# A change to a kernel

A Trainium2 kernel in raw Bass. Each change is traced through the code before it is run; then its result is given, and at the end why.

## The inputs

The reference program's inputs, by name, type and shape:

~~~text
L0_attn_x: float32 [4, 512, 128]
L0_attn_w_qkv: float32 [128, 384]
L0_attn_w_proj: float32 [128, 128]
L0_ffn_Wg: float32 [8, 128, 128]
L0_ffn_Wu: float32 [8, 128, 128]
L0_ffn_Wd: float32 [8, 128, 128]
L0_ffn_Wr: float32 [128, 8]
L0_ffn_temperature: float32 [1]
L1_attn_Wq: float32 [128, 128]
L1_attn_bq: float32 [128]
L1_attn_Wk: float32 [128, 128]
L1_attn_bk: float32 [128]
L1_attn_Wv: float32 [128, 128]
L1_attn_bv: float32 [128]
L1_attn_Wo: float32 [128, 128]
L1_attn_bo: float32 [128]
L1_ffn_router_w: float32 [32, 128]
L1_ffn_router_bias: float32 [32]
L1_ffn_gate_w: float32 [32, 128, 128]
L1_ffn_up_w: float32 [32, 128, 128]
L1_ffn_down_w: float32 [32, 128, 128]
L1_ffn_sgate_w: float32 [512, 128]
L1_ffn_sup_w: float32 [512, 128]
L1_ffn_sdown_w: float32 [128, 512]
~~~

## The kernel

This version passes the check below. Parts that the changes do not touch are left out, as marked.

~~~python
import math
from contextlib import ExitStack
import numpy as np
import concourse.bass as bass
from concourse import mybir
F32 = mybir.dt.float32
F32R = mybir.dt.float32r
U32 = mybir.dt.uint32
I32 = mybir.dt.int32
ALU = mybir.AluOpType
ACT = mybir.ActivationFunctionType
AX = mybir.AxisListType.X
P = 128
# ... lines 14 to 16 left out
        self.inc = sem, step
# ... lines 18 to 21 left out
def build(nc, a, out):
    B, S, D = a["x"].shape
    T = B * S
    NT = T // P
    TB = S // P
    GW = 4 * P
    NG = T // GW
    PE, DVE, SCL, POOL, SP = nc.tensor, nc.vector, nc.scalar, nc.gpsimd, nc.sync
    with ExitStack() as ctx:
        def sb(name, shape, dt=F32, scope=ctx):
            return scope.enter_context(nc.sbuf_tensor(name, shape, dt))
        def signal(name, step=1):
            return Signal(ctx.enter_context(nc.semaphore(name)), step)
        banks = ctx.enter_context(nc.psum_tensor("banks", [P, 8, 512], F32))
        bank = [banks[:, n, :] for n in range(8)]
        x = sb("x", [P, NT, D])
        ROW = D + 12
        rows_x = sb("rows_x", [P, NT, ROW])
        xn = rows_x[:, :, 0:D]
        xnT = sb("xnT", [P, T])
        ident = sb("ident", [P, P])
        ident2 = sb("ident2", [P, 64])
        headmask = sb("headmask", [P, 16])
        blockones = sb("blockones", [P, P])
        iota_e = sb("iota_e", [P, 32])
        mhalf = sb("mhalf", [P, NT])
        ones, before = sb("ones", [P, P]), sb("before", [P, P])
        upto = sb("upto", [32, 64])
        steps128 = sb("steps128", [32, 16])
        own, spare = sb("own", [P, 1]), sb("spare", [P, P])
        zeros = sb("zeros", [P, ROW])
        off_center, primed = sb("off_center", [P, 1]), sb("primed", [P, 1])
        stats = sb("stats", [P, NT, 6])
        mv = sb("mv", [P, NT, 2])
        rstd = sb("rstd", [P, NT])
        x_loaded = [signal(f"x_loaded{g}", 16) for g in range(NG)]
# ... lines 58 to 66 left out
        def load_small(name, shape, src):
            t = sb(name, shape)
# ... lines 69 to 71 left out
        Wr0, temp = sb("Wr0", [D, 8]), sb("temp", [P, 1])
# ... lines 73 to 82 left out
        def constants():
# ... lines 84 to 96 left out
            POOL.iota(rows_x[:, :, D + 4:D + 8], pattern=[[4 * P, NT], [1, 4]], base=0, channel_multiplier=4,
# ... lines 98 to 132 left out
        def PO(instruction):
            instruction.then_inc(*pool_chain.inc)
            links["pool"] += 1
            POOL.wait_ge(*pool_chain(links["pool"]))
        def keep_busy(n, b):
            for _ in range(n):
                PE.matmul(b[:, 0:3 * D], ident[:, :], wqkv[:, :], start=True, stop=True)
        def keep_warm(n, b):
            for _ in range(n):
# ... lines 142 to 147 stand in the diff
            def statistics(self, g, ready):
                ts = range(4 * g, 4 * g + 4)
                DVE.wait_ge(*ready)
                for t in ts:
                    last = DVE.bn_stats(out=stats[:, t, :], in_=x[:, t, :])
                DV(last)
                for t in ts:
                    last = DVE.bn_aggr(out=mv[:, t, :], in_=stats[:, t, :])
                DV(last)
                DVE.tensor_scalar(rstd[:, 4 * g:4 * g + 4], mv[:, 4 * g:4 * g + 4, 1], 1e-5, None, ALU.add).then_inc(*var_ready.inc)
            def power(self, g):
                r = rstd[:, 4 * g:4 * g + 4]
                POOL.wait_ge(*var_ready(self.first + g + 1))
                POOL.tensor_tensor(r, r, mhalf[:, 4 * g:4 * g + 4], ALU.pow).then_inc(*rstd_ready.inc)
            def normalise(self, g):
                DVE.wait_ge(*rstd_ready(self.first + g + 1))
                if self.first:
# ... lines 165 to 170 stand in the diff
                if self.turn[g]:
                    PE.wait_ge(*xT_ready(self.turn[g]))
                for t in range(4):
                    last = PE.transpose(bank[6][:, t * P:(t + 1) * P], xn[:, 4 * g + t, :], ident[:, :])
                last.then_inc(*xT_transposed.inc)
            def copy(self, g):
                SCL.wait_ge(*self.transposed(g))
                SCL.copy(xnT[:, g * GW:(g + 1) * GW], bank[6][:, :]).then_inc(*xT_ready.inc)
            def transposed(self, g):
                return xT_transposed(self.turn[g] + 1)
            def ready(self, g):
                return xT_ready(self.turn[g] + 1)
        norms = [Norm(NG * n) for n in range(4)] + [Norm(16, (16, 17, 19, 21)), Norm(20, (18, 20, 22, 23))]
        x_high, x_low = sb("x_high", [P, T], F32R), sb("x_low", [P, T], F32R)
        class Expert:
            def __init__(self, name, scope=ctx):
                self.w = sb(f"w{name}", [P, 3, P], F32, scope)
                self.high, self.low = (sb(f"w_{n}{name}", [P, 2, P], F32R, scope) for n in ("high", "low"))
        kept = [Expert(f"{n}") for n in range(4)]
        sg = [sb(f"sg{p}", [P, GW]) for p in range(2)]
        hT = [sb(f"hT{p}", [P, GW]) for p in range(2)]
        wtab = sb("wtab", [P, NT, 32])
# ... lines 193 to 200 left out
        r_home = sb("r_home", [P, 4, NT, 32])
        r = {n: r_home[:, i, :, :] for i, n in enumerate("abcd")}
        top = sb("top", [P, NT, 8])
        topi = sb("topi", [P, NT, 8], U32)
        topf = sb("topf", [P, NT, 8])
        red = {n: sb(f"red_{n}", [P, NT]) for n in ("a", "b", "c", "d")}
        class FFN0:
            E = 8
            PARTS = ((0, 1), (1, 2), (2, NG))
            @staticmethod
            def logits(g, norm):
                PE.wait_ge(*norm.ready(g))
                if g in (1, 2):
                    PE.wait_ge(*route_exp_in(g))
                for t in range(4 * g, 4 * g + 4):
                    last = PE.matmul(bank[7][:, 256 + t * 8:264 + t * 8], xnT[:, t * P:(t + 1) * P], Wr0[:, :], start=True, stop=True)
                last.then_inc(*logits_done.inc)
            @staticmethod
            def scalar_route(n):
                lo, hi = FFN0.PARTS[n]
                z, fb = (r[k][:, 4 * lo:4 * hi, 0:8] for k in "ad")
                SCL.wait_ge(*route_exp_in(n + 1))
                SCL.activation(z, z, ACT.Tanh, scale=0.5).then_inc(*route_exp_done.inc)
                SCL.wait_ge(*route_exp_done(3 * n + 1))
                SCL.activation(fb, z, ACT.Abs, scale=0.5, bias=off_center[:, 0:1]).then_inc(*route_exp_done.inc)
                SCL.wait_ge(*route_exp_done(3 * n + 2))
                SCL.activation(fb, fb, ACT.Tanh, scale=-1.0 / 0.6).then_inc(*route_exp_done.inc)
            @staticmethod
            def route(n):
                lo, hi = FFN0.PARTS[n]
                ids, N = slice(4 * lo, 4 * hi), 4 * (hi - lo)
# ... lines 232 to 238 left out
                yield "read"
# ... lines 240 to 244 left out
                yield "powers"
# ... lines 246 to 249 left out
                yield "cubes"
# ... lines 251 to 255 left out
                yield "zone"
# ... lines 257 to 260 left out
                yield "best"
# ... lines 262 to 267 left out
                yield "two"
# ... lines 269 to 273 left out
                yield "weights"
        NE, TOPK, SHARED = 32, 4, 4
        TILES = T * TOPK // P + NE - 1
        QUADS = (TILES + 3) // 4
        SLOT, GOAL_WEIGHT, WEIGHT = slice(D, D + TOPK), slice(D + TOPK, ROW), slice(D + 2 * TOPK, ROW)
# ... lines 279 to 285 left out
        class Routed:
            loaded, down_loaded = [signal(f"routed_loaded{p}", 16) for p in range(2)], signal("routed_down_loaded", 16)
            high_ready, low_ready = signal("routed_high_ready"), signal("routed_low_ready")
            high, low = sb("routed_high", [P, NE, 2 * P], F32R), sb("routed_low", [P, NE, 2 * P], F32R)
            down = sb("routed_down", [P, NE, P])
        routed = Routed()
        def parts_of(home):
            flat, taken = home[:, :, :].rearrange("p e c -> p (e c)").bitcast(F32), [0]
            def part(*shape):
                start = taken[0]
                taken[0] += math.prod(shape)
                piece = flat[:, start:taken[0]]
                return piece if len(shape) == 1 else piece.rearrange("p (a b) -> p a b", b=shape[1])
# ... lines 299 to 306 left out
        back_loaded = [signal(f"back_loaded{g}", 16) for g in range(NG)]
# ... lines 308 to 312 left out
        def product3(ps, expert, n, cols):
            PE.matmul(ps, expert.high[:, n, :], x_high[:, cols], start=True, stop=False)
            PE.matmul(ps, expert.high[:, n, :], x_low[:, cols], start=False, stop=False)
            return PE.matmul(ps, expert.low[:, n, :], x_high[:, cols], start=False, stop=True)
        class Sorted:
            def __init__(self, name, scope, norm, splits, steps, ins, outs, another):
                def own_sb(n, shape, dt=F32):
                    return sb(f"{n}_{name}", shape, dt, scope)
                self.own_sb, self.scope, self.norm, self.another = own_sb, scope, norm, another
                self.splits, self.first, self.steps, self.ins, self.outs = splits, steps, steps + 4 * SHARED, ins, outs
                self.expert_of, self.so_far = own_sb("expert_of", [P, NG, TOPK, 4]), own_sb("so_far", [P, NG + 1, NE])
                self.place, self.row_of = own_sb("place", [P, 4 * TOPK]), own_sb("row_of", [P, NG, 4 * TOPK], U32)
# ... lines 325 to 329 left out
                self.power, self.whole = own_sb("power", [P, 4, TOPK]), own_sb("whole", [P, 4, TOPK])
                self.table = own_sb("table", [1, 2, P], I32)
                self.expert_at, self.spare_at, self.valid = (own_sb(n, [P, P]) for n in ("expert_at", "spare_at", "valid"))
            VECTOR = ("variance", "normalised", "scores", "top", "hot", "counted", "weights", "rows")
            TABLES = ("count", "tiles", "table")
            SOON = dict(variance=0, normalised=1, transposes=2, copy=3, logits=3, split=4, scores=4, top=4, hot=5, counted=5,
                        exp=5, rank=5, weights=6, rows=6, low=7, count=7, tiles=8, table=9)
            SPREAD = dict(SOON, top=5, hot=6, counted=6, rank=6, weights=7, rows=7, low=9)
            def scalar_split(self, g):
                cols = slice(g * GW, (g + 1) * GW)
                SCL.wait_ge(*up_done(self.first // NG * (g + 1)))
                SCL.wait_ge(*self.norm.ready(g))
                SCL.copy(x_high[:, cols], xnT[:, cols]).then_inc(*x_high_ready.inc)
            def scalar_exp(self, g):
                SCL.wait_ge(*route_exp_in(self.ins + g + 1))
                SCL.activation(self.power[:, :, :], self.power[:, :, :], ACT.Tanh, scale=0.5).then_inc(*route_exp_done.inc)
            def pool_dispatch(self, g, power_after):
                POOL.wait_ge(*rows_ready(g + 1))
                for i in range(4 * TOPK):
                    if i == power_after and g < NG - 1:
                        self.norm.power(g + 1)
                    POOL.indirect_dma_start(sorted_rows, bass.IndirectOffsetOnAxis(self.row_of[:, g, i:i + 1], 0),
                                            rows_x[:, 4 * g + i % 4, :], None).then_inc(*dispatched.inc)
            def vector_group(self, g, updated):
# ... lines 354 to 360 stand in the diff
                DV(DVE.tensor_tensor(zg, bank[7][:, 0:P].rearrange("p (t e) -> p t e", e=NE),
                                     rbias[:, :].unsqueeze(1).broadcast_to([P, 4, NE]), ALU.add))
                for t in ts:
                    last = DVE.max(out=top[:, t, :], in_=z[:, t, :])
                DV(last)
                DVE.tensor_tensor(power, top[:, ids, 0:TOPK], top[:, ids, 0:1].broadcast_to([P, 4, TOPK]), ALU.subtract).then_inc(*route_exp_in.inc)
                yield "scores"
                for t in ts:
                    last = DVE.max_index(out=topi[:, t, :], in_max=top[:, t, :], in_values=z[:, t, :])
# ... lines 370 to 390 left out
                DV(DVE.tensor_scalar(whole, power, -1.0, 1.0, ALU.mult, ALU.add))
                DV(DVE.reciprocal(whole, whole))
                DV(DVE.scalar_tensor_tensor(out=power, in0=power, scalar=1.0, in1=whole, op0=ALU.add, op1=ALU.mult))
                DV(DVE.tensor_reduce(out=total, in_=power, axis=AX, op=ALU.add))
                DV(DVE.tensor_scalar(total, total, 1e-12, 2.0, ALU.max, ALU.mult))
                DV(DVE.reciprocal(total, total))
                DVE.tensor_tensor(rows_x[:, ids, WEIGHT], power, total.unsqueeze(2).broadcast_to([P, 4, TOPK]), ALU.mult)
                yield "weights"
# ... lines 399 to 406 left out
            def vector_low(self, g):
                cols = slice(g * GW, (g + 1) * GW)
                DVE.wait_ge(*x_high_ready(self.splits + g + 1))
                DVE.tensor_tensor(x_low[:, cols], xnT[:, cols], x_high[:, cols], ALU.subtract).then_inc(*sorted_low_ready.inc)
            def tensor_logits(self, g):
# ... lines 412 to 414 left out
                for t in range(4):
                    cols = slice((4 * g + t) * P, (4 * g + t + 1) * P)
# ... lines 417 to 464 left out
            def tensor_tables(self):
                PE.wait_ge(*rows_ready(NG))
                PE.matmul(bank[7][0:32, 0:1], self.so_far[:, NG, :], ones[:, 0:1], start=True, stop=True).then_inc(*count_mm.inc)
# ... lines 468 to 487 left out
            def vector_shared_add(self, g):
                xg = x[:, 4 * g:4 * g + 4, :]
                DVE.wait_ge(*down_done(self.first + 4 * g + 4))
                DVE.scalar_tensor_tensor(out=xg, in0=bank[4 + g % 2][:, :].rearrange("p (j d) -> p j d", d=D), scalar=0.5,
                                         in1=xg, op0=ALU.mult, op1=ALU.add).then_inc(*shared_added.inc)
            def tensor_gate_up(self, s, experts, loads):
                g, e = divmod(s - self.first, SHARED)
                q, cols = s % 2, slice(g * GW, (g + 1) * GW)
# ... lines 496 to 505 left out
            def tensor_down(self, s, experts):
                g, e = divmod(s - self.first, SHARED)
# ... lines 508 to 510 left out
                elif e == 0 and self.first:
                    PE.wait_ge(*scaled_done(self.first - 1 + g))
# ... lines 513 to 516 left out
            def tiles(self):
# ... lines 518 to 522 left out
                t_high, t_low = ([own_sb(f"t_{n}{p}", [P, GW], F32R) for p in range(2)] for n in ("high", "low"))
# ... lines 524 to 532 left out
                def sync_engine():
# ... lines 534 to 536 left out
                    SP.wait_ge(*dispatched(4 * TOPK * NG))
                    for q in range(QUADS):
# ... lines 539 to 546 left out
                        if q == 3 and self.another:
# ... lines 548 to 550 left out
                    for g in range(NG):
# ... lines 552 to 561 left out
                def scalar_engine():
                    def high(q):
# ... lines 564 to 566 left out
                        SCL.copy(t_high[q % 2][:, :], bank[q % 2][:, :]).then_inc(*t_high_ready.inc)
# ... lines 568 to 573 left out
                    def evict_hT(q):
# ... lines 575 to 578 left out
                        SCL.copy(hT[q % 2][:, :], bank[6][:, :]).then_inc(*hrT_ready.inc)
                    def weighted_y(q):
# ... lines 581 to 584 left out
                        for i in range(4):
                            cols = slice(i * P, (i + 1) * P)
# ... lines 587 to 599 left out
                def vector_engine():
# ... lines 601 to 605 left out
                    def goals(q):
                        rows, js = tile[q % 3], slice(4 * q, 4 * q + 4)
# ... lines 608 to 628 left out
                def tensor_engine():
                    PE.wait_ge(*table_ready(1))
                    PE.wait_ge(*shared_added(NG))
# ... lines 632 to 634 left out
                    def transposes(q):
                        PE.wait_ge(*tile_loaded[q % 3](4 * (q // 3) + 4))
                        if q > 1:
                            PE.wait_ge(*t_low_ready(q - 1))
                        for i in range(4):
                            last = PE.transpose(bank[q % 2][:, i * P:(i + 1) * P], tile[q % 3][:, i, 0:D], ident[:, :])
                        last.then_inc(*tT_mm.inc)
                    expert = {}
                    def gate_up_rows(q):
# ... lines 644 to 650 left out
                        for i in range(4):
                            ps, rows = pairs(q)[:, i, :], slice(i * P, (i + 1) * P)
                            w = bass.ds(expert[4 * q + i], 1)
                            PE.matmul(ps, t_high[q % 2][:, rows], routed.high[:, w, :].rearrange("p o c -> p (o c)"), start=True, stop=False)
                            PE.matmul(ps, t_high[q % 2][:, rows], routed.low[:, w, :].rearrange("p o c -> p (o c)"), start=False, stop=False)
# ... lines 656 to 693 left out
                self.paired, self.combined = ([s(g + 1) for g in range(NG)] for s in (pair_added, combined))
                for s in (mask_ready, rank_mm, rows_ready, shared_added, combined, sorted_low_ready, pair_added):
                    s.ends(NG)
                for s in (count_mm, tiles_ready, upto_mm, spread_ready, spread_mm, table_ready):
                    s.ends(1)
                dispatched.ends(4 * TOPK * NG)
# ... lines 700 to 731 left out
        def high_part(expert, i):
            SCL.wait_ge(*expert_loaded[i // 4](4))
            SCL.copy(expert.high[:, :, :], expert.w[:, 0:2, :]).then_inc(*w_high_ready.inc)
        def low_part(expert, i):
            POOL.wait_ge(*w_high_ready(i + 1))
            POOL.tensor_tensor(expert.low[:, :, :], expert.w[:, 0:2, :], expert.high[:, :, :], ALU.subtract).then_inc(*w_low_ready.inc)
        def ffn0(updated, outer, norm, srt=None, following=None):
            first = not x_high_ready.base
            inner = outer.enter_context(ExitStack())
            name = "01"[not first]
            experts = kept + [Expert(f"{n}_{name}", inner) for n in range(4, 12 if srt else 8)]
            ys = [sb(f"ys{p}_{name}", [P, GW], F32, inner) for p in range(2)]
            fresh = experts[0:8] if first else experts[4:12]
            known = 0 if first else 4
            rows, STEPS = FFN0.E, NG * FFN0.E
            steps = STEPS + (4 * SHARED if srt else 0)
# ... lines 748 to 753 stand in the diff
            def following_at(s, piece):
                return [g for g in range(NG - 1) if following and s == rows * (g + 1) + FOLLOWING[piece]]
            def add(engine, s):
                g = s // rows
                xg = x[:, 4 * g:4 * g + 4, :]
                engine.wait_ge(*scaled_done(s + 1))
                if s % rows:
                    engine.wait_ge(*added(s))
                engine.tensor_tensor(xg, ys[s % 2][:, :].rearrange("p (j d) -> p j d", d=D), xg, ALU.add).then_inc(*added.inc)
            def sync_engine():
                if not first:
                    SP.wait_ge(*updated[-1])
                load_experts(fresh[0:4], a["ffn0_w"][known:known + 4, :, :, :], 0)
                if first:
                    load_x(2)
                    load_x(3)
                load_experts(fresh[4:8], a["ffn0_w"][4:8, :, :, :] if first else a["ffn1_w"][0:4, :, :, :], 1)
                if srt:
                    for c in range(8):
                        SP.dma_start(routed.down[:, 4 * c:4 * c + 4, :], a["ffn1_w"][4 + 4 * c:8 + 4 * c, :, 2, :]
                                     .rearrange("e k n -> k e n")).then_inc(*routed.down_loaded.inc)
            def pool_engine():
                def low(g):
                    cols = slice(g * GW, (g + 1) * GW)
                    POOL.wait_ge(*x_high_ready(g + 1))
                    POOL.tensor_tensor(x_low[:, cols], xnT[:, cols], x_high[:, cols], ALU.subtract).then_inc(*x_low_ready.inc)
                norm.power(0)
# ... lines 781 to 801 stand in the diff
                        if following and s == rows * (g + 1) + 1:
                            following.power(g)
                if srt:
                    POOL.wait_ge(*zeroed(NE))
                    for g, transfers in enumerate((6, 4, 3, 0)):
                        srt.pool_dispatch(g, transfers)
# ... lines 808 to 813 stand in the diff
                if first:
                    high_part(fresh[0], 0)
                    high_part(fresh[1], 1)
                FFN0.scalar_route(0)
                norm.copy(1)
# ... lines 819 to 825 stand in the diff
                        SCL.wait_ge(*wtab_ready(g + 1))
                    SCL.wait_ge(*down_done(s + 1))
                    if s > 1:
                        SCL.wait_ge(*added(s - 1))
                    for j in range(4):
                        t = 4 * g + j
                        last = SCL.mul(ys[s % 2][:, j * P:(j + 1) * P], bank[4 + s % 2][:, j * P:(j + 1) * P], wtab[:, t, e:e + 1])
                    last.then_inc(*scaled_done.inc)
                for s in range(steps):
                    if s < STEPS:
                        SCL.wait_ge(*gate_done(s + 1))
                        if s > 1:
                            SCL.wait_ge(*hidden_done(s - 1))
# ... lines 839 to 848 stand in the diff
                        srt.norm.copy(g)
                    for g in groups_at(s, "split"):
                        srt.scalar_split(g)
                    for g in groups_at(s, "exp"):
# ... lines 853 to 860 stand in the diff
                def split(g):
                    cols = slice(g * GW, (g + 1) * GW)
                    DVE.wait_ge(*norm.ready(g))
                    DVE.tensor_copy(x_high[:, cols], xnT[:, cols]).then_inc(*x_high_ready.inc)
                def hidden(s):
                    DVE.wait_ge(*silu_done(s + 1))
                    DVE.wait_ge(*up_done(s + 1))
                    if s > 1:
                        DVE.wait_ge(*down_done(s - 1))
# ... lines 870 to 888 stand in the diff
                    if s < STEPS:
                        hidden(s)
                    else:
                        srt.vector_shared(s)
                        g, e = divmod(s - STEPS, SHARED)
                        if g and e == 0:
# ... lines 895 to 906 stand in the diff
                    for g in groups_at(s, "low"):
                        srt.vector_low(g)
                    for piece in Sorted.TABLES:
                        if NG - 1 in groups_at(s, piece):
                            next(tables)
                    if POOL_ADDS < s <= STEPS:
                        add(DVE, s - 1)
                    for g in groups_at(s, "variance"):
                        assert next(pieces[g]) == "variance"
# ... lines 916 to 922 stand in the diff
                def gate_up(s):
                    if s >= STEPS:
                        return srt.tensor_gate_up(s, experts[8:12], 4)
                    g, e = divmod(s, rows)
                    q, cols = s % 2, slice(g * GW, (g + 1) * GW)
                    if s > 1:
                        PE.wait_ge(*silu_done(s - 1))
                    if g == 0 and e >= known:
                        PE.wait_ge(*w_low_ready(e - known + 1))
# ... lines 932 to 947 left out
                if first:
# ... lines 949 to 952 left out
                keep_warm(2, bank[5])
                if first:
                    PE.wait_ge(*route_loaded(2))
                FFN0.logits(0, norm)
                norm.transposes(1)
                keep_warm(3, bank[5])
                tables = srt.tensor_tables() if srt else None
                gate_up(0)
# ... lines 961 to 970 stand in the diff
                        srt.norm.transposes(g)
                    for g in groups_at(s, "logits"):
                        srt.tensor_logits(g)
                    for g in groups_at(s, "rank"):
                        srt.tensor_rank(g)
                    for piece in Sorted.TABLES:
                        if NG - 1 in groups_at(s, piece):
                            next(tables)
# ... lines 979 to 987 left out
            stage_ends(2 * NG if srt else NG, steps, fresh_loads, 3 + (NG if srt else 0), 9 + (NG if srt else 0))
            x_low_ready.ends(NG)
# ... lines 990 to 996 left out
        HALF = [slice(0, 64), slice(64, P)]
# ... lines 998 to 1000 left out
        def attn0(updated, scope, norm):
            def own(name, shape):
                return sb(name, shape, F32, scope)
            in_high, in_low, in_down = (parts_of(home) for home in (routed.high, routed.low, routed.down))
            qT, kT = own("qT", [P, T]), in_high(T)
            v_sb = in_high(NT, D)
# ... lines 1007 to 1059 left out
            def item(i):
                k = PAIRS[i % NK]
                return i // NK, k, slice(32 * (k // 2), 32 * (k // 2) + 32)
# ... lines 1063 to 1070 left out
            def pool_engine():
                norm.power(NG - 1)
# ... lines 1073 to 1084 left out
                for c in range(8):
                    chunk = slice(4 * c, 4 * c + 4)
# ... lines 1087 to 1089 left out
                    POOL.tensor_copy(routed.high[:, chunk, :], routed.low[:, chunk, :].bitcast(F32)).then_inc(*routed.high_ready.inc)
                    POOL.wait_ge(*routed.high_ready(c + 1))
                    POOL.tensor_tensor(routed.low[:, chunk, :], routed.low[:, chunk, :].bitcast(F32), routed.high[:, chunk, :],
                                       ALU.subtract).then_inc(*routed.low_ready.inc)
            def sync_engine():
                SP.wait_ge(*W_ready(B))
                SP.wait_ge(*KB_ready(B))
                for c in range(8):
                    if c > 1:
                        SP.wait_ge(*routed.high_ready(c - 1))
                    SP.dma_start(routed.low[:, 4 * c:4 * c + 4, :].bitcast(F32),
                                 a["ffn1_w"][4 + 4 * c:8 + 4 * c, :, 0:2, :].rearrange("e k c n -> k e (c n)")).then_inc(*routed.loaded[c % 2].inc)
            def scalar_engine():
                SCL.wait_ge(*updated[-1])
                SCL.wait_ge(*smalls)
                for b in range(B):
                    if b == 2:
                        norm.copy(NG - 1)
                    cols = slice(b * S, (b + 1) * S)
                    SCL.wait_ge(*q_mm(b + 1))
                    SCL.mul(qT[:, cols], bank[3 * (b % 2)][:, :], HD ** -0.5).then_inc(*q_ready.inc)
                    SCL.wait_ge(*v_mm(b + 1))
                    SCL.copy(v_sb[:, b * TB:(b + 1) * TB, :], bank[3 * (b % 2) + 2][:, :].rearrange("p (j d) -> p j d", d=D)).then_inc(*v_ready.inc)
                def exp3(i):
                    b, k, _ = item(i)
                    SCL.wait_ge(*m3_ready(i + 1))
                    if i > 3:
                        SCL.wait_ge(*t3_mm(i - 3))
                    SCL.activation(E3[i % 4][:, :], bank[i % 4][:, :], ACT.Exp, bias=m3[:, b, k:k + 1],
                                   accum_out=s3[:, b, k:k + 1]).then_inc(*e3_ready.inc)
                def kernel2(n):
# ... lines 1121 to 1124 left out
                    elif step == 2 and b < B:
# ... lines 1126 to 1128 left out
                        SCL.copy(KT[:, :, :], pv(bank[6])).then_inc(*KT_ready.inc)
                def evict3(i):
                    if not by_dve(i):
# ... lines 1132 to 1134 left out
                        SCL.copy(E3T[i % 8], slot(i)[:, :]).then_inc(*t3_act.inc)
                def evict_yT(q):
                    SCL.wait_ge(*yT_mm(q + 1))
                    SCL.copy(yT[:, q, :], bank[4 + q % 2][:, 0:P]).then_inc(*yT_ready.inc)
# ... lines 1139 to 1162 left out
                def evict1(t):
                    for h in range(2):
# ... lines 1165 to 1167 left out
                        SCL.copy(E1T[t % 2][:, 4 * h:4 * h + 4, :],
                                 bank[3 + h][:, :].rearrange("p (k t) -> p k t", t=P)).then_inc(*t1_ready.inc)
                def evict_sv(t):
# ... lines 1171 to 1173 left out
                    SCL.copy(svT[t % 2][:, :], bank[6][:, 0:P]).then_inc(*svT_ready.inc)
                for n in range(NT + 3):
                    if n < NT:
                        exp1(n)
                    if 0 < n <= NT:
# ... lines 1179 to 1181 left out
            def vector_engine():
                DVE.wait_ge(*updated[-1])
# ... lines 1184 to 1188 left out
                def landmarks(b):
                    cols = slice(b * S, (b + 1) * S)
                    DVE.wait_ge(*q_ready(b + 1))
                    DVE.wait_ge(*k_ready(b + 1))
                    for src, lm in ((qT, qlm), (kT, klm)):
                        last = DVE.tensor_reduce(out=lm[:, b, :], in_=src[:, cols].rearrange("p (m r) -> p m r", r=R), axis=AX, op=ALU.add)
                    last.then_inc(*lm_sum.inc)
                    DVE.wait_ge(*lm_sum(b + 1))
                    for lm in (qlm, klm):
                        last = DVE.tensor_scalar(lm[:, b, :], lm[:, b, :], 1.0 / R, None, ALU.mult)
                    last.then_inc(*lm_ready.inc)
                    DVE.wait_ge(*lm_ready(b + 1))
                    DVE.tensor_tensor(QB[:, b, :].rearrange("p (h m) -> p h m", m=M),
                                      qlm[:, b, :].unsqueeze(1).broadcast_to([P, H, M]), hm, ALU.mult).then_inc(*QB_ready.inc)
                norm.statistics(NG - 1, updated[NG - 1])
                evict_k(0)
                norm.normalise(NG - 1)
                evict_k(1)
                for b in range(B):
                    landmarks(b)
                    if b + 2 < B:
                        evict_k(b + 2)
                DVE.wait_ge(*attn0_const(1))
                def max3(i):
                    b, k, _ = item(i)
                    DVE.wait_ge(*s3_mm(i + 1))
                    DVE.tensor_reduce(out=m3[:, b, k:k + 1], in_=bank[i % 4][:, :], axis=AX, op=ALU.max, negate=True).then_inc(*m3_ready.inc)
                def kernel2(n):
                    b, step = divmod(n, 4)
# ... lines 1218 to 1308 left out
                for n in range(NT + 4):
                    if n < NT:
                        softmax1(n)
                    if 1 < n <= NT + 1:
# ... lines 1313 to 1315 left out
            def tensor_engine():
                PE.wait_ge(*smalls)
                for b in range(B):
                    cols = slice(b * S, (b + 1) * S)
# ... lines 1320 to 1323 left out
                    if b == 2:
                        norm.transposes(NG - 1)
# ... lines 1326 to 1414 left out
                for n in range(6):
                    for b in range(B):
# ... lines 1417 to 1420 left out
                        times(b, A[b], slice(0, TC), AA_mm[b])
                    for b in range(B):
                        PE.wait_ge(*Q_ready[b](n + 1))
                        times(b, Q[b], slice(M if n == 5 else 0, TC), QQ_mm[b])
# ... lines 1425 to 1466 left out
                for n in range(NT + 4):
                    if n < NT:
                        scores1(n)
                    if 0 < n <= NT:
                        transpose1(n - 1)
                    if 1 < n <= NT + 1:
                        values1(n - 2)
                    if 2 < n <= NT + 2:
# ... lines 1475 to 1485 left out
            res_done.ends(NT)
            return done
        def attn1(earlier, outer, norm, srt):
            inner = outer.enter_context(ExitStack())
            def own(name, shape):
                return sb(name, shape, F32, inner)
# ... lines 1492 to 1506 left out
            LATE = dict(normalised=1, transposes=2, copy=2, logits=3, split=3, scores=3, top=4, hot=4, counted=4, exp=4, rank=5,
                        weights=5, rows=5, low=6, count=6, tiles=7, table=8)
            LAST = B - 1
            def pool_engine():
                for i in range(SHARED):
                    low_part(kept[i], i)
                earlier.pool_pair(0)
                earlier.pool_pair(1)
                norm.power(0)
                POOL.wait_ge(*xn_ready(norm.first + 1))
                earlier.pool_pair(2)
                norm.power(1)
                earlier.pool_pair(3)
                norm.power(2)
                norm.power(3)
                srt.norm.power(0)
                for b, transfers in enumerate((3, 1, 1, 0)):
                    srt.pool_dispatch(b, transfers)
            def scalar_engine():
                def evict_q(b):
                    SCL.wait_ge(*q_mm(b + 1))
                    SCL.activation(qT[b % 2][:, :], bank[0][:, :], ACT.Identity, bias=bqs[:, 0:1], scale=SC).then_inc(*q_ready.inc)
                def evict_k(b):
                    SCL.wait_ge(*k_mm(b + 1))
                    SCL.activation(kT[b % 2][:, :], bank[1][:, :], ACT.Identity, bias=bk1[:, 0:1]).then_inc(*k_ready.inc)
                def evict_v(b):
                    for h, n in ((0, 4), (1, NW - 4)):
                        SCL.wait_ge(*v_mm(2 * b + h + 1))
                        SCL.copy(vw[b % 2][:, 4 * h * D:(4 * h + n) * D], bank[2 + h][:, 0:n * P]).then_inc(*v_ready.inc)
                def exp(b, h):
# ... lines 1537 to 1539 left out
                    for k in range(len(HALVES[h])):
                        w = WA * h + k
                        last = SCL.activation(Ew[h][:, k, :], bank[h][:, k * P:(k + 1) * P], ACT.Exp, bias=mw[:, b, w:w + 1],
                                              accum_out=sw[:, b, w:w + 1])
                    last.then_inc(*ew_ready.inc)
                def evict(b, h):
# ... lines 1546 to 1548 left out
                    SCL.copy(EwT[h][:, :, :].rearrange("p w q -> p (w q)"), bank[2 + h][:, 0:len(HALVES[h]) * P]).then_inc(*ewT_ready.inc)
                def averages(b):
# ... lines 1551 to 1554 left out
                    SCL.activation(o[:, 0:64], bo[:, 0:64], ACT.Identity, bias=bv1[:, 0:1])
                    SCL.activation(o[:, 64:S - 64], bo[:, 64:S - 64], ACT.Identity, bias=bv1[:, 0:1], scale=0.5)
                    SCL.activation(o[:, S - 64:S], bo[:, S - 64:S], ACT.Identity, bias=bv1[:, 0:1]).then_inc(*oT_ready.inc)
# ... lines 1558 to 1562 left out
                norm.copy(0)
# ... lines 1564 to 1566 left out
                for b in range(B):
                    if b:
                        srt.norm.copy(b - 1)
                    exp(b, 0)
                    exp(b, 1)
                    if b:
                        srt.scalar_exp(b - 1)
                        srt.scalar_split(b - 1)
                        if b < LAST:
                            norm.copy(b + 1)
                    evict(b, 0)
                    if b == 0:
                        norm.copy(1)
# ... lines 1580 to 1585 left out
                for s in range(steps):
                    srt.scalar_shared(s)
                    if s == LATE["copy"]:
                        srt.norm.copy(LAST)
                    if s == LATE["split"]:
# ... lines 1591 to 1593 left out
            def vector_engine():
# ... lines 1595 to 1602 left out
                def scale(b, h):
# ... lines 1604 to 1614 left out
                def routed_piece(b, piece):
                    assert next(pieces[b]) == piece
                earlier.vector_combine(0)
                norm.statistics(0, earlier.combined[0])
                earlier.vector_combine(1)
                norm.normalise(0)
                norm.statistics(1, earlier.combined[1])
                earlier.vector_combine(2)
                norm.normalise(1)
                maximum(0, 0)
                maximum(0, 1)
                norm.statistics(2, earlier.combined[2])
                scale(0, 0)
                scale(0, 1)
                earlier.vector_combine(3)
                norm.statistics(3, earlier.combined[3])
                norm.normalise(2)
                for b in range(B):
                    if b:
                        maximum(b, 0)
                        maximum(b, 1)
                        for piece in ("scores", "top"):
                            routed_piece(b - 1, piece)
                        scale(b, 0)
                        scale(b, 1)
                        for piece in ("hot", "counted", "weights", "rows"):
                            routed_piece(b - 1, piece)
# ... lines 1642 to 1645 left out
                    if b == 0:
                        norm.normalise(3)
                    if b < LAST:
                        routed_piece(b, "normalised")
                for s in range(steps):
# ... lines 1651 to 1654 left out
                    for piece in Sorted.VECTOR[1:]:
                        if s == LATE[piece]:
                            routed_piece(LAST, piece)
                    if s == LATE["low"]:
                        srt.vector_low(LAST)
                    for piece in Sorted.TABLES:
                        if s == LATE[piece]:
                            next(tables)
                srt.vector_shared_add(NG - 1)
            def tensor_engine():
# ... lines 1665 to 1684 left out
                def scores(b, h):
                    PE.wait_ge(*q_ready(b + 1))
                    PE.wait_ge(*k_ready(b + 1))
                    for k, w in enumerate(HALVES[h]):
                        win = slice(w * 64, w * 64 + P)
# ... lines 1690 to 1750 left out
                for s in range(steps):
# ... lines 1752 to 1755 left out
                    if s == LATE["logits"]:
# ... lines 1757 to 1759 left out
                    for piece in Sorted.TABLES:
                        if s == LATE[piece]:
                            next(tables)
# ... lines 1763 to 1769 left out
            stage_ends(NG, steps, SHARED, NG, NG)
# ... lines 1771 to 1775 left out
        with ExitStack() as scope:
            updated = ffn0([s(1) for s in x_loaded], scope, norms[0], following=norms[1])
        clear_sorted_rows()
        with ExitStack() as scope:
            updated = attn0(updated, scope, norms[1])
        with ExitStack() as scope:
            one = Sorted("0", scope, norms[3], NG, 32, 3, 9, True)
            ffn0(updated, scope, norms[2], srt=one)
        with ExitStack() as scope:
            two = Sorted("1", scope, norms[5], 0, 0, 0, 0, False)
            attn1(one, scope, norms[4], two)
        stored = signal("stored", 16)
        o = out.rearrange("b (t p) d -> p (b t) d", p=P)
        for g in range(NG):
            two.pool_pair(g)
            two.vector_combine(g)
            SP.wait_ge(*two.combined[g])
            SP.dma_start(o[:, 4 * g:4 * g + 4, :], x[:, 4 * g:4 * g + 4, :]).then_inc(*stored.inc)
        SP.wait_ge(*stored(NG))
_X = "x wqkv wproj Wr temp WrT rbias Wq Wk Wv Wo bq bk bv bo ffn0_w ffn1_w".split()
# ... lines 1796 to 1825 left out
~~~

## The check

Each version is built for the chip and then run in the instruction-level simulator with its race detector on. The run must end, and the outputs must be finite and agree with the reference within bounds. A version can fail by a data race, a semaphore race, a deadlock, NaN or inf, wrong values, a read of memory that it has not written, or a refusal by the build. The simulator fills memory that was never written with NaN and refuses most reads of bytes that still belong to an earlier tile.

## Change 1, to the kernel above

~~~diff
--- before.py
+++ after.py
@@ -142,6 +142,8 @@
                 PE.matmul(b[:, 0:P], ident[:, :], ident[:, :], start=True, stop=True)
         var_ready, rstd_ready, xn_ready = signal("var_ready"), signal("rstd_ready"), signal("xn_ready")
         xT_transposed, xT_ready = signal("xT_transposed"), signal("xT_ready")
+        shift_ready = signal("shift_ready")
+        shift = sb("shift", [P, NT])
         class Norm:
             def __init__(self, first, turn=None):
                 self.first, self.turn = first, turn or range(first, first + NG)
@@ -165,6 +167,18 @@
                     DVE.wait_ge(*norms[self.first // NG - 1].transposed(g))
                 for t in range(4 * g, 4 * g + 4):
                     last = DVE.tensor_scalar(xn[:, t, :], x[:, t, :], mv[:, t, 0:1], rstd[:, t:t + 1], ALU.subtract, ALU.mult)
+                last.then_inc(*xn_ready.inc)
+            def shifted(self, g):
+                ts = slice(4 * g, 4 * g + 4)
+                DVE.wait_ge(*rstd_ready(self.first + g + 1))
+                DVE.scalar_tensor_tensor(out=shift[:, ts], in0=mv[:, ts, 0], scalar=-1.0, in1=rstd[:, ts], op0=ALU.mult,
+                                         op1=ALU.mult).then_inc(*shift_ready.inc)
+            def scalar_normalise(self, g):
+                SCL.wait_ge(*shift_ready(self.first + g + 1))
+                if self.first:
+                    SCL.wait_ge(*norms[self.first // NG - 1].transposed(g))
+                for t in range(4 * g, 4 * g + 4):
+                    last = SCL.activation(xn[:, t, :], x[:, t, :], ACT.Identity, scale=rstd[:, t:t + 1], bias=shift[:, t:t + 1])
                 last.then_inc(*xn_ready.inc)
             def transposes(self, g):
                 PE.wait_ge(*xn_ready(self.first + g + 1))
@@ -354,7 +368,10 @@
                 ts, ids = range(4 * g, 4 * g + 4), slice(4 * g, 4 * g + 4)
                 self.norm.statistics(g, updated[g])
                 yield "variance"
-                self.norm.normalise(g)
+                if self.another:
+                    self.norm.shifted(g)
+                else:
+                    self.norm.normalise(g)
                 yield "normalised"
                 zg, power, whole = z[:, ids, :], self.power[:, :, :], self.whole[:, :, :]
                 DVE.wait_ge(*logits_done(self.splits + g + 1))
@@ -748,6 +765,7 @@
             fresh_loads = len(fresh)
             summed = [added(rows * (g + 1)) for g in range(NG)]
             POOL_ADDS = 12 if srt else STEPS
+            parts_at = {1: (4, 5), 2: (6, 7)} if first else {0: (0, 1), 1: (2, 3), 6: (4, 5), 7: (6, 7)}
             def groups_at(s, piece):
                 return [g for g in range(NG) if srt and s == rows * (g + 1) + (srt.SPREAD if g in (1, 2) else srt.SOON)[piece]]
             FOLLOWING = dict(statistics=1, normalised=4, transposes=5, copy=6)
@@ -781,21 +799,16 @@
                 norm.power(1)
                 low(0)
                 if first:
-                    low_part(fresh[0], 0)
-                    low_part(fresh[1], 1)
-                norm.power(2)
-                if first:
-                    low_part(fresh[2], 2)
-                    low_part(fresh[3], 3)
-                low_parts = {0: (4, 5), 1: (6, 7)} if first else {0: (0, 1), 1: (2, 3), 6: (4, 5), 7: (6, 7)}
+                    for i in range(4):
+                        low_part(fresh[i], i)
                 for s in range(POOL_ADDS):
-                    for i in low_parts.get(s, ()):
+                    for i in parts_at.get(s, ()):
                         low_part(fresh[i], i)
-                    if s == 0:
-                        norm.power(3)
+                    if s in (2, 4):
+                        norm.power(s // 2 + 1)
                     add(POOL, s)
-                    if s in (2, 5, 6):
-                        low({2: 1, 5: 2, 6: 3}[s])
+                    if s in (2, 7, 8):
+                        low({2: 1, 7: 2, 8: 3}[s])
                     if srt and s == rows - 1:
                         srt.norm.power(0)
                     for g in range(NG - 1):
@@ -808,6 +821,8 @@
             def scalar_engine():
                 if first:
                     SCL.activation(primed[:, :], off_center[:, :], ACT.Silu)
+                norm.scalar_normalise(0)
+                norm.scalar_normalise(1)
                 norm.copy(0)
                 SCL.wait_ge(*norm.ready(0))
                 SCL.copy(x_high[:, 0:GW], xnT[:, 0:GW]).then_inc(*x_high_ready.inc)
@@ -819,7 +834,6 @@
                 if first:
                     high_part(fresh[2], 2)
                     high_part(fresh[3], 3)
-                high_parts = {0: (4, 5), 1: (6, 7)} if first else {0: (0, 1), 1: (2, 3), 6: (4, 5), 7: (6, 7)}
                 def scale(s):
                     g, e = divmod(s, rows)
                     if s in (0, rows, 2 * rows):
@@ -839,10 +853,10 @@
                         SCL.activation(sg[s % 2][:, :], bank[s % 2][:, :], ACT.Silu).then_inc(*silu_done.inc)
                     else:
                         srt.scalar_shared(s)
-                    for i in high_parts.get(s, ()):
+                    for i in parts_at.get(s, ()):
                         high_part(fresh[i], i)
-                    if s in (4, 5):
-                        norm.copy(s - 2)
+                    if s in (6, 7):
+                        norm.copy(s - 4)
                     for g in following_at(s, "copy"):
                         following.copy(g)
                     for g in groups_at(s, "copy"):
@@ -853,8 +867,14 @@
                         srt.scalar_exp(g)
                     if 0 < s <= STEPS:
                         scale(s - 1)
-                    if s in (2, 7):
-                        FFN0.scalar_route((s + 3) // 5)
+                    if s in (3, 5):
+                        norm.scalar_normalise(s // 2 + 1)
+                    for g in following_at(s, "normalised"):
+                        following.scalar_normalise(g)
+                    for g in groups_at(s, "normalised"):
+                        srt.norm.scalar_normalise(g)
+                    if s in (2, 9):
+                        FFN0.scalar_route(1 if s == 2 else 2)
                 if not srt:
                     scale(STEPS - 1)
             def vector_engine():
@@ -870,19 +890,17 @@
                     DVE.tensor_tensor(hT[s % 2][:, :], sg[s % 2][:, :], bank[2 + s % 2][:, :], ALU.mult).then_inc(*hidden_done.inc)
                 norm.statistics(0, updated[0])
                 norm.statistics(1, updated[1])
-                norm.normalise(0)
+                norm.shifted(0)
                 if first:
                     DVE.wait_ge(*route_loaded(2))
                     DV(DVE.reciprocal(temp[:, 0:1], temp[:, 0:1]))
-                norm.normalise(1)
+                norm.shifted(1)
                 routes = [FFN0.route(n) for n in range(3)]
-                assert next(routes[0]) == "read"
-                norm.statistics(2, updated[2])
-                for piece in ("powers", "cubes"):
+                for piece in ("read", "powers", "cubes"):
                     assert next(routes[0]) == piece
                 routed_at = {0: ((0, "zone"), (0, "best"), (0, "two")), 1: ((0, "weights"),), 2: ((1, "read"),), 3: ((1, "powers"),),
-                             4: ((1, "cubes"), (1, "zone")), 5: ((1, "best"),), 6: ((1, "two"),), 7: ((1, "weights"), (2, "read")),
-                             8: ((2, "powers"), (2, "cubes")), 9: ((2, "zone"),), 10: ((2, "best"), (2, "two")), 11: ((2, "weights"),)}
+                             4: ((1, "cubes"), (1, "zone")), 5: ((1, "best"),), 6: ((1, "two"),), 7: ((1, "weights"),),
+                             9: ((2, "read"), (2, "powers")), 10: ((2, "cubes"), (2, "zone")), 11: ((2, "best"), (2, "two")), 15: ((2, "weights"),)}
                 pieces = [srt.vector_group(g, summed) for g in range(NG)] if srt else []
                 tables = srt.vector_tables() if srt else None
                 for s in range(steps):
@@ -895,12 +913,12 @@
                             srt.vector_shared_add(g - 1)
                     for n, piece in routed_at.get(s, ()):
                         assert next(routes[n]) == piece
-                    if s == 1:
-                        norm.statistics(3, updated[3])
-                    if s in (2, 3):
-                        norm.normalise(s)
-                    if s in (1, 5, 6):
-                        split({1: 1, 5: 2, 6: 3}[s])
+                    if s in (1, 3):
+                        norm.statistics(s // 2 + 2, updated[s // 2 + 2])
+                    if s in (3, 5):
+                        norm.shifted(s // 2 + 1)
+                    if s in (1, 7, 8):
+                        split({1: 1, 7: 2, 8: 3}[s])
                     for piece in Sorted.VECTOR[1:]:
                         for g in groups_at(s, piece):
                             assert next(pieces[g]) == piece
@@ -916,7 +934,7 @@
                     for g in following_at(s, "statistics"):
                         following.statistics(g, summed[g])
                     for g in following_at(s, "normalised"):
-                        following.normalise(g)
+                        following.shifted(g)
                 if srt:
                     srt.vector_shared_add(NG - 1)
             def tensor_engine():
@@ -961,10 +979,10 @@
                 for s in range(steps):
                     if s + 1 < steps:
                         gate_up(s + 1)
-                    if s in (3, 4):
-                        norm.transposes(s - 1)
-                    if s in (1, 5, 6):
-                        FFN0.logits({1: 1, 5: 2, 6: 3}[s], norm)
+                    if s in (5, 6):
+                        norm.transposes(s - 3)
+                    if s in (1, 7, 8):
+                        FFN0.logits({1: 1, 7: 2, 8: 3}[s], norm)
                     for g in following_at(s, "transposes"):
                         following.transposes(g)
                     for g in groups_at(s, "transposes"):
~~~

### Trace

1. Hunks in diff order.
 - New `shift_ready` semaphore and `shift` buffer [P, NT].
 - New `shifted` (DVE: reads `mv` and `rstd`, writes `shift`, increments `shift_ready`) and `scalar_normalise` (SCL: reads `x`, `rstd`, `shift`, writes `xn`, increments `xn_ready`).
 - `vector_group`: `shifted` when `self.another`, otherwise `normalise`.
 - `parts_at` replaces the two part tables; for the first ffn0 the keys become 1 and 2.
 - Pool: `power(2)`, `power(3)` move to s=2, 4; `low(2)`, `low(3)` to s=7, 8.
 - SCL: `scalar_normalise(0)` and `(1)` ahead of `copy(0)`; copies 2 and 3 at s=6, 7; `scalar_normalise` 2 and 3 at s=3, 5, plus those for `following` and `srt.norm`; `scalar_route(2)` at s=9.
 - DVE: `shifted` replaces `normalise`; statistics at s=1, 3; splits at 1, 7, 8; route 2 spread over 9 to 15.
 - PE: transposes at s=5, 6; logits at 1, 7, 8.

2. Operands of the new instructions. `shifted` is a DVE `scalar_tensor_tensor` over `mv[:, ts, 0]`, `rstd[:, ts]` and `shift[:, ts]`, all SBUF fp32 starting at partition 0. The activation takes `scale=rstd[:, t:t + 1]` and `bias=shift[:, t:t + 1]`, both [P,1]; the Trainium skill (ScalarE: Activation LUTs) gives out = func(scale * in + bias) and allows per-partition pointers for both. So x*rstd − mean*rstd is the same normalisation. `shift` costs NT*4 bytes per partition, which is small. Legal.

3. First ffn0, data order. SCL reads `rstd` written by Pool: DVE waits `rstd_ready(self.first + g + 1)` before `shifted`, and SCL waits `shift_ready`, so the chain covers `rstd`. `x` is covered too, since statistics waits `*ready` on the same DVE chain. `shift` is complete because the increment sits on its producer. PE then waits `xn_ready`, incremented by the last SCL activation. Closed.

4. First ffn0, start-up. Is there a cycle? DVE runs statistics 0 and 1, then `shifted(0)` (to 1) and `shifted(1)` (to 2). Pool runs `power(0)`, then `power(1)`. SCL waits 1 and then 2, both arriving without help from SCL, and only then `copy(0)`. No cycle here.

5. First ffn0, loop.
 - s=1: DVE `statistics(2)`; Pool s=2 `power(2)`; DVE s=3 `shifted(2)` (to 3); SCL s=3 `scalar_normalise(2)`.
 - s=3: DVE `statistics(3)`; Pool s=4 `power(3)`; DVE s=5 `shifted(3)` (to 4); SCL s=5.
 - Pool s=4 needs `add(3)`, which needs `scaled_done(4)` from SCL s=4, earlier than SCL s=5.
 - PE transposes 2 at s=5; SCL `copy(2)` at s=6; PE transposes 3 at s=6 waits for that copy; SCL reaches it after `gate_done(7)`, and gate_up(6) was issued at PE s=5.
 - DVE splits 2 and 3 at s=7, 8, Pool `low(2)` and `low(3)` at 7, 8, well before group 2's gate_up(16).
 - Parts 4, 5 at s=1 serve gate_up(4), issued at PE s=3; parts 6, 7 at s=2 serve gate_up(6), issued at s=5.
 Runs through.

6. Route 2. Logits 2 and 3 come at PE s=7, 8; "read" comes at DVE s=9; `scalar_route(2)` comes at SCL s=9 after that step's silu. The "weights" piece at s=15 precedes `scale(16)`, run at SCL s=17 and waiting `wtab_ready(3)`. Piece bodies are left out, but the positions are consistent.

7. `following` = `norms[1]`, first = 4. `following_at` yields `for g in range(NG - 1)`, that is g = 0, 1, 2. At s=12, 20, 28 DVE does `following.shifted(g)`, taking `shift_ready` to 5, 6, 7, and SCL waits 4+g+1 = 5, 6, 7. SCL issues silu of step s before waiting, so DVE's `hidden(s)` is not held. These three close.

8. The fourth group of `norms[1]`. Who increments `shift_ready` for g=3? In `attn0` the DVE code is `norm.statistics(NG - 1, updated[NG - 1])`, `evict_k(0)`, `norm.normalise(NG - 1)`. `normalise` ends with `last.then_inc(*xn_ready.inc)` only. So `xn_ready` reaches 8 after this norm, but `shift_ready` stays at 7. Inside `attn0` nothing waits on `shift_ready`, so this stage ends normally. Its `xn_ready` increment from DVE also follows the seventh from SCL: the DVE side waits `updated`, which follows `scaled_done(32)` and hence PE's work past `transposes(2)`.

9. Second ffn0: `norms[2]`, first = 8 (NG = 4, as the constants 16 and 20 for the last two norms agree). `scalar_normalise(g)` waits `shift_ready(8 + g + 1)`.
 - SCL `scalar_normalise(0)` waits 9. DVE `shifted(0)` takes the count from 7 to 8, `shifted(1)` from 8 to 9. SCL passes one increment late.
 - SCL `scalar_normalise(1)` waits 10. The next DVE increment is the third, `shifted(2)` at `if s in (3, 5)` with s=3.
 Can DVE reach s=3? In the loop at s=0 it runs `hidden(0)`, whose first line is `DVE.wait_ge(*silu_done(s + 1))`, needing a Silu that SCL issues only in its own loop, after `scalar_normalise(1)`, `copy(0)`, `copy(1)` and the rest. SCL cannot pass its wait for 10, so `silu_done` never advances. DVE and SCL wait on each other.

10. Could something lift the count or the base? `shifted` has the only increment of `shift_ready`. Its calls are the four in the first ffn0, three by `following`, two at the second start-up, then those in the loop and in `vector_group`. The `vector_group` calls for `norms[3]` also lie in DVE's loop after `hidden`. No changed line calls `shift_ready.ends`; left-out lines are untouched and cannot name a signal introduced by this change. `Signal`'s body is partly left out, but `x_high_ready.base` and `.ends(...)` show that a rebasing is explicit. The shortfall stands.

11. The other DVE route out. Before the loop DVE must run `read`, `powers`, `cubes` of route 0, with bodies left out. Whether they stop DVE or not, `hidden(0)` does. PE is also held: `transposes(1)` waits `xn_ready(10)`, and SCL supplied only the ninth.

12. Remaining places, briefly. `norms[3]` would wait 13 to 16, with the same shortage of one. `norms[4]` and `norms[5]` use `normalise` in `attn1` and on the `self.another` False branch, so they do not touch `shift_ready`. `rows_x` writes by SCL cover columns 0:D, apart from the iota's columns D+4 on.

13. Weighing. The first ffn0 and `attn0` appear sound in order and values. The fault is one missing `shift_ready` increment for the last group of `norms[1]`, normalised in `attn0` by the old method. It is met on every schedule at the start of the second ffn0: the ScalarEngine waits for a count of 10 while the semaphore stands at 9, and the VectorEngine waits for a Silu behind that wait. The forecast is a deadlock, with no race or wrong value expected before it.

Verdict before the run: it deadlocks (chance of passing: 3 in 100).

### Result

The version deadlocked.

~~~text
DeadlockException: Deadlock detected!
simulate(): machine quiescent with 36 timeline(s) still parked — deadlock:
  core 0 I-4972: parked on SemWait { wait: SyncWait { sync_type: semaphore, id: 116, ant_name: Some("x_high_ready"), wait_mode: sem_ge_imm, wait_value: Some(5), wait_reg: None }, receive_overhead_ns: 35 }
  core 0 I-5245: parked on SemWait { wait: SyncWait { sync_type: semaphore, id: 115, ant_name: Some("shift_ready"), wait_mode: sem_ge_imm, wait_value: Some(10), wait_reg: None }, receive_overhead_ns: 4 }
  core 0 I-5722: parked on SemWait { wait: SyncWait { sync_type: semaphore, id: 131, ant_name: Some("logits_done"), wait_mode: sem_ge_imm, wait_value: Some(5), wait_reg: None }, receive_overhead_ns: 7 }
[cut]
~~~

## Trying a fix

Steps 8 and 9 found it: I-5245 waits for 10 on `shift_ready`, one above the count left after `attn0` used `normalise`. The cut list's `x_high_ready` 5 and `logits_done` 5 belong to other timelines. `attn0` must supply the eighth increment, with the ScalarEngine normalising that group.

~~~diff
--- before.py
+++ after.py
@@ -868,4 +868,6 @@
                     if 0 < s <= STEPS:
                         scale(s - 1)
+                    if s in (2, 9):
+                        FFN0.scalar_route(1 if s == 2 else 2)
                     if s in (3, 5):
                         norm.scalar_normalise(s // 2 + 1)
@@ -874,6 +876,4 @@
                     for g in groups_at(s, "normalised"):
                         srt.norm.scalar_normalise(g)
-                    if s in (2, 9):
-                        FFN0.scalar_route(1 if s == 2 else 2)
                 if not srt:
                     scale(STEPS - 1)
@@ -1123,4 +1123,5 @@
                 for b in range(B):
                     if b == 2:
+                        norm.scalar_normalise(NG - 1)
                         norm.copy(NG - 1)
                     cols = slice(b * S, (b + 1) * S)
@@ -1221,5 +1222,5 @@
                 norm.statistics(NG - 1, updated[NG - 1])
                 evict_k(0)
-                norm.normalise(NG - 1)
+                norm.shifted(NG - 1)
                 evict_k(1)
                 for b in range(B):
~~~

`shift_ready` reaches 8 in `attn0`, so later waits match. At s=9 of the second ffn0, DVE runs "powers" before `shifted(0)` of `norms[3]`; if that left-out body waits for `route_exp_done`, as is likely, SCL's old order would deadlock. Moving `scalar_route(2)` first is harmless either way. The left-out PE lines in `attn0` and route 2's overlap with the sorted pieces up to s=15 remain risks. A pass is more likely than not. Chance of passing: 77 in 100.

The patched version gave wrong values.

~~~text
output 0 (4, 512, 128): relative error 2.442e-01 (under 2e-2 is asked for); farthest at (3, 60, 90): -3.68035888671875 for -0.33265992999076843
~~~

### A second try, on top of the first

The deadlock of the first try is gone, and wrong values that it hid now show, with no race or NaN reported. `normalise` rounds x - mean, then multiplies by `rstd`. `scalar_normalise` rounds mean * rstd into `shift` and adds it to x * rstd, so `xn` differs in its last bits; expert choices are discrete, and a near-tie likely flips at (3, 60, 90). The other suspect is route 2's "weights", moved from s=11 to 15: `Sorted` group 0 now runs at s=12 to 14 and likely shares buffers in left-out lines. The message cannot separate the two. The repair must restore the rounding on the ScalarEngine, by centring and then scaling, and finish route 2 at s=11. The wait between the two passes can use `xn_ready`, counted twice per group.

~~~diff
--- before.py
+++ after.py
@@ -172,6 +172,8 @@
                 ts = slice(4 * g, 4 * g + 4)
                 DVE.wait_ge(*rstd_ready(self.first + g + 1))
-                DVE.scalar_tensor_tensor(out=shift[:, ts], in0=mv[:, ts, 0], scalar=-1.0, in1=rstd[:, ts], op0=ALU.mult,
-                                         op1=ALU.mult).then_inc(*shift_ready.inc)
+                DVE.tensor_scalar(shift[:, ts], mv[:, ts, 0], -1.0, None, ALU.mult).then_inc(*shift_ready.inc)
+            def count(self, g):
+                n = self.first + g + 1
+                return n + min(n, 4 * NG)
             def scalar_normalise(self, g):
                 SCL.wait_ge(*shift_ready(self.first + g + 1))
@@ -179,8 +181,12 @@
                     SCL.wait_ge(*norms[self.first // NG - 1].transposed(g))
                 for t in range(4 * g, 4 * g + 4):
-                    last = SCL.activation(xn[:, t, :], x[:, t, :], ACT.Identity, scale=rstd[:, t:t + 1], bias=shift[:, t:t + 1])
+                    last = SCL.activation(xn[:, t, :], x[:, t, :], ACT.Identity, bias=shift[:, t:t + 1])
+                last.then_inc(*xn_ready.inc)
+                SCL.wait_ge(*xn_ready(self.count(g) - 1))
+                for t in range(4 * g, 4 * g + 4):
+                    last = SCL.mul(xn[:, t, :], xn[:, t, :], rstd[:, t:t + 1])
                 last.then_inc(*xn_ready.inc)
             def transposes(self, g):
-                PE.wait_ge(*xn_ready(self.first + g + 1))
+                PE.wait_ge(*xn_ready(self.count(g)))
                 if self.turn[g]:
                     PE.wait_ge(*xT_ready(self.turn[g]))
@@ -901,5 +907,5 @@
                 routed_at = {0: ((0, "zone"), (0, "best"), (0, "two")), 1: ((0, "weights"),), 2: ((1, "read"),), 3: ((1, "powers"),),
                              4: ((1, "cubes"), (1, "zone")), 5: ((1, "best"),), 6: ((1, "two"),), 7: ((1, "weights"),),
-                             9: ((2, "read"), (2, "powers")), 10: ((2, "cubes"), (2, "zone")), 11: ((2, "best"), (2, "two")), 15: ((2, "weights"),)}
+                             9: ((2, "read"), (2, "powers")), 10: ((2, "cubes"), (2, "zone")), 11: ((2, "best"), (2, "two"), (2, "weights"))}
                 pieces = [srt.vector_group(g, summed) for g in range(NG)] if srt else []
                 tables = srt.vector_tables() if srt else None
@@ -1533,5 +1539,5 @@
                 earlier.pool_pair(1)
                 norm.power(0)
-                POOL.wait_ge(*xn_ready(norm.first + 1))
+                POOL.wait_ge(*xn_ready(norm.count(0)))
                 earlier.pool_pair(2)
                 norm.power(1)
~~~

Centring and scaling round at the same two points as `normalise`, so `xn` should match the passing kernel, and route 2 ends before `Sorted` group 0 reads its scores at s=12. No semaphore is added. The first 16 groups raise `xn_ready` by two each, to 32, and the later DVE groups by one, so `norms[4]` starts at 33; all printed waits follow `count`. A left-out wait on `xn_ready`, or a value fault elsewhere, would break it. Chance of passing: 70 in 100.

The patched version passed the check.

The run confirms that the counts close and the values agree; it was not run on a chip. The patch cures the faults. "must restore the rounding" is unproven: the reading of (3, 60, 90) and the shared buffers are guesses at left-out lines. "one above the count left after `attn0`" is false: 7 was left. "The deadlock of the first try is gone" names the wrong version: the deadlock was the change's, and the first try ran to the end. "`Sorted` group 0 now runs at s=12 to 14" suggests a move, but its steps did not move. All of route 2's pieces moved later, and only "weights" passed the `Sorted` "scores" at s=12. The patch adds a second ScalarE pass and a wait for each group, and "weights" loses its later place.

## Why change 1 failed

The rule for the hang is in the code: `scalar_normalise` waits for an absolute count, `shift_ready(self.first + g + 1)`, so every earlier group has to give one increment. Before the change `normalise` needed no `shift_ready`. A chip would hang as well; the Trainium skill (Debugging Trainium Hangs) names unsatisfiable semaphore waits as a cause.

Behind it, at s=9 of the second `ffn0`, ScalarE would wait in `srt.norm.scalar_normalise(0)` for a `shifted(0)` that DVE runs only after route 2's "powers". That piece's body is left out and probably waits for `scalar_route(2)`. No run tested this order.

The wrong values may come from an ordering fault: a piece must not be moved behind another piece that overwrites values it still needs. Route 2's "weights" ended at s=11, before `Sorted` group 0's "scores" at s=12; the change put it at 15. DVE waits on its own `dve_chain` after these instructions (`DV`), so no race is raised there. The shared storage would stand in left-out lines: the printed slices of `r` and `top` go by tile, with tiles 8 to 15 for route 2 and tiles 0 to 3 for `Sorted` group 0. The run did not separate this from the rounding.

The trace in hindsight. Step 8 decided the hang, with the count of 9 against 10 in step 9. Two details of where engines park are off. Step 9 places DVE at `hidden(0)`; DVE stops earlier, likely on the `logits_done` wait for 5 in I-5722, before the loop. In step 11, "PE is also held: `transposes(1)` waits `xn_ready(10)`", but PE meets `FFN0.logits(0, norm)` first, which waits for `copy(0)`, itself behind ScalarE's wait for 10. The result bears out step 10: no unseen line lifts the count.

Step 6's "the positions are consistent" rested on unseen bodies. It checked "weights" only against `scale(16)`, not against the `Sorted` pieces at s=12 to 14, and it overlooked that ScalarE issued `srt.norm.scalar_normalise(0)` before `scalar_route(2)` at s=9. The patched version reverses that order and ends route 2 at s=11. Step 13's "The fault is one missing `shift_ready` increment" was too narrow, since wrong values showed once the count was mended. Step 2's "the same normalisation" holds in exact arithmetic; the fused form rounds differently.

To carry over. When a semaphore is waited on by a global index such as `self.first + g + 1`, and a change splits one method into a signalling half and a waiting half, check that every group of every earlier instance still increments it, including groups handled in another stage. When a piece is moved later in a schedule, check it also against the other pieces that it now passes on the same engine.
